# A change to a kernel

A Trainium2 kernel in Tile for eight cores. Each change is traced through the code before it is run; then its result is given, and at the end why.

## The inputs

From the reference program:

~~~python
kernel_name = 'mk_adj_ffn_d1_adj_r2_f2d2fd'
~~~

The reference program's inputs, by name, type and shape, before any split over the cores:

~~~text
x: bfloat16 [10000, 128]
adj: bfloat16 [10000, 10000]
L0_gnn_item_feat: bfloat16 [10000, 128]
L0_gnn_W_item: bfloat16 [128, 128]
L0_gnn_b_item: bfloat16 [128]
L0_gnn_W_user: bfloat16 [128, 128]
L0_gnn_b_user: bfloat16 [128]
L0_ffn_W_ih: bfloat16 [512, 128]
L0_ffn_W_hh: bfloat16 [512, 128]
L0_ffn_b_ih: bfloat16 [512]
L0_ffn_b_hh: bfloat16 [512]
L0_ffn_W_lin: bfloat16 [2, 128]
L0_ffn_b_lin: bfloat16 [2]
L0_ffn_fw_att: bfloat16 [1, 128]
L0_ffn_bw_att: bfloat16 [1, 128]
~~~

## The kernel

This version passes the check below. Parts that the changes do not touch are left out, as marked.

~~~python
import numpy as np
import ml_dtypes
import concourse.bass as bass
import concourse.tile as tile
from concourse import mybir
from concourse.expressions_rust import smin
from concourse.replica_groups import get_cc_xor_peer_info
ACT = mybir.ActivationFunctionType
ALU = mybir.AluOpType
BF = mybir.dt.bfloat16
F32 = mybir.dt.float32
U32 = mybir.dt.uint32
L = 20
K = 64
BATCH = [(4, 4)] * 3 + [(2, 2)] * 3 + [(1, 2)] * 2
STARTS = [min(63 * r, 436) for r in range(8)]
FIRST = [0] + [1] * 6 + [63 * 6 + 64 - 436]
TOL = 2.0 ** -6
HB = 8
SOFT = 8
GSC = [0.5, 0.5, 1.0, 0.5]
def act(n):
    return 0.055 + 0.00083 * n
def dve(n):
    return 0.07 + 0.00104 * n
def pool(n):
    return 0.12 + 0.0021 * n
class Sched:
    def __init__(self):
        self.free, self.ev, self.res, self.chains = {}, {}, {}, []
        self.end = 0.0
    def add(self, gen, prio, t=0.0):
        c = dict(gen=gen, prio=prio, t=t, eng=None, req=None, dead=False)
        self.chains.append(c)
        self._next(c, None)
    def _next(self, c, val):
        try:
            c["req"] = c["gen"].send(val)
        except StopIteration:
            c["dead"] = True
    def signal(self, key, t=None):
        self.ev[key] = self.end if t is None else t
    def pool(self, name, bufs):
        self.res[name] = dict(bufs=bufs, n=0, rel={})
    def release(self, name, k):
        self.res[name]["rel"][k] = self.end
    def run(self):
        while True:
# ... lines 49 to 92 left out
            self._next(best, None)
def op(eng, cost):
    return ("op", eng, cost)
def wait(key):
    return ("wait", key)
def acq(name, make):
    return ("acq", name, make)
def input_shard_spec():
    return {}
# ... lines 102 to 104 left out
    avg = np.full((128, 128), 1.0 / 128, np.float32)
# ... lines 106 to 109 left out
    ind = np.zeros((8, 4 * K), np.float32)
# ... lines 111 to 114 left out
def kernel(tc, ins, outs):
    nc = tc.nc
    out = outs[0]
    V, S, G, PE, SY = nc.vector, nc.scalar, nc.gpsimd, nc.tensor, nc.sync
# ... lines 119 to 122 left out
    pid = SY.partition_id()
# ... lines 124 to 127 left out
    with ExitStack() as es:
        cst = es.enter_context(tc.sbuf_pool(name="cst", bufs=1))
# ... lines 130 to 134 left out
        E = mybir.EngineType
        fixed = es.enter_context(ExitStack())
        fixed.enter_context(tc.manual_schedule(engines={E.PE, E.DVE, E.Activation, E.Pool, E.SP}))
        NEWT = V
        pida = G.partition_id()
        pidx2 = G.snap(pida, min_val=0, max_val=7)
        N = L * K
        I32 = mybir.dt.int32
        feat = ins["L0_gnn_item_feat"]
        sq = cst.tile([128, 384], BF, name="sq")
        S.dma_start(out=sq[:], in_=t_sq[:, :])
        wnat = cst.tile([128, 10, 128], BF, name="wnat")
        S.dma_start(out=wnat[:, 0, :], in_=ins["L0_gnn_W_item"][:, :])
        xr = cst.tile([128, 10, 128], BF, name="xr")
        SY.dma_start(out=xr[:], in_=ins["x"][bass.ds(row0, K * L), :].rearrange("(p j) d -> p j d", j=10))
        bi = cst.tile([128, 128], BF, name="bi")
        S.dma_start(out=bi[:], in_=ins["L0_gnn_b_item"][:].partition_broadcast(128))
        Fr = big.tile([128, 40, 256], BF, name="Fr")
# ... lines 153 to 161 left out
        bu8 = cst.tile([128, 1], BF, name="bu8")
        G.dma_start(out=bu8[:], in_=ins["L0_gnn_b_user"][:].unsqueeze(1))
        zero = cst.tile([128, 512], BF, name="zero")
        V.memset(zero[:], 0.0)
        brow = cst.tile([128, 128], BF, name="brow")
        V.memset(brow[:], 0.0)
        G.dma_start(out=brow[0:4, :], in_=ins["L0_ffn_b_ih"][:].rearrange("(j p) -> j p", j=4))
        G.dma_start(out=brow[4:8, :], in_=ins["L0_ffn_b_hh"][:].rearrange("(j p) -> j p", j=4))
        ind_f = cst.tile([8, 4 * K], F32, name="ind_f")
        G.dma_start(out=ind_f[:], in_=t_ind[:, :])
        late = cst.tile([128, 8], BF, name="late")
        G.dma_start(out=late[:, 0:2], in_=ins["L0_ffn_W_lin"][:, :].rearrange("l h -> h l"))
        G.dma_start(out=late[:, 2:3], in_=ins["L0_ffn_fw_att"][:, :].rearrange("o h -> h o"))
        G.dma_start(out=late[:, 3:4], in_=ins["L0_ffn_bw_att"][:, :].rearrange("o h -> h o"))
        G.dma_start(out=late[:, 4:6], in_=ins["L0_ffn_b_lin"][:].partition_broadcast(128))
# ... lines 177 to 198 left out
        SY.dma_start(out=wnat[:, 1, :], in_=ins["L0_gnn_W_user"][:, :])
        SY.dma_start(out=wnat[:, 2:6, :], in_=ins["L0_ffn_W_ih"][:, :].rearrange("(j p) d -> p j d", p=128))
        SY.dma_start(out=wnat[:, 6:10, :], in_=ins["L0_ffn_W_hh"][:, :].rearrange("(j p) d -> p j d", p=128))
        core = cst.tile([128, 8], F32, name="core")
        G.dma_start(out=core[:], in_=t_core[bass.ds(pidx2, 1), 0:8].squeeze(0).partition_broadcast(128))
        maskf = cst.tile([128, K], F32, name="maskf")
        G.dma_start(out=maskf[:], in_=t_core[bass.ds(pidx2, 1), 8:8 + K].squeeze(0).partition_broadcast(128))
        idb, cen, avg = sq[:, 0:128], sq[:, 128:256], sq[:, 256:384]
        bi4 = cst.tile([128, 512], BF, name="bi4")
        for j in range(4):
            S.copy(bi4[:, 128 * j:128 * j + 128], bi[:])
        idft = cst.tile([128, 128], F32, name="idf")
        G.tensor_copy(idft[:], idb)
        idf = idft[:]
        onf = cst.tile([128, 128], F32, name="onf")
        V.memset(onf[:], 1.0)
        hE = cst.tile([128, K + 1], BF, name="hE")
        V.memset(hE[:], 0.0)
        CE = cst.tile([128, K + 1], F32, name="CE")
        V.memset(CE[:], 0.0)
        wl = cst.tile([128, 2, 128], BF, name="wl")
        V.memset(wl[:], 1.0)
        G1 = [cst.tile([128, 4 * K], F32, name=f"gp{i}") for i in range(2)]
        V.memset(G1[0][:, 3 * K:4 * K], 0.0)
        wT = cst.tile([128, 10, 128], BF, name="wT")
        sd = Sched()
        for nm, b in (("m", 2), ("acc", 2), ("zA", 2), ("zB", 2), ("ft", 3), ("raw", 4), ("rawl", 2), ("tr", 3), ("w", 1)):
            sd.pool(nm, b)
        psm = lambda n, dt=F32: acq("m", lambda: ps_m.tile([128, n], dt, name="m"))
        zt = lambda nm, n: acq(nm, lambda: ps_z.tile([128, n], F32, name=nm))
        for h in range(4):
            sd.signal(("F", h), 13.2 + 2.0 * h)
        hS = big.tile([128, 80, 128], BF, name="hS")
        xT = cst.tile([128, N], BF, name="xT")
        xhu = cst.tile([128, N], BF, name="xhu")
        fts = {}
        def weight(j):
            p, k = yield psm(128, BF)
            yield op("PE", 0.07)
            PE.transpose(p[:], wnat[:, j, :], idb)
            yield op("Activation", 0.17)
            S.activation(wT[:, j, :], p[:], ACT.Copy, scale=1.0 if j < 2 else GSC[j - 2] if j < 6 else 0.5 * GSC[j - 6])
            sd.release("m", k)
            sd.signal(("w", j))
        def featT(par):
            for c4 in range(par, 20, 2):
                yield wait(("F", c4 // 5))
                ft, kf = yield acq("ft", lambda: wrk.tile([128, 512], BF, name="ft", bufs=3))
                nm = "acc" if par else "m"
                p, k = yield acq(nm, lambda: (ps_a if par else ps_m).tile([128, 512], BF, name=nm))
# ... lines 249 to 261 left out
        def featM(par):
            nm = "zB" if par else "zA"
            yield wait(("w", 0))
            for c4 in range(par, 20, 2):
# ... lines 266 to 276 left out
                if late_:
                    yield op("Activation", 0.478)
                    S.copy(o, hp[:])
                else:
                    yield op("DVE", 0.6)
                    V.tensor_tensor(o, hp[:], bi4[:], ALU.add)
                sd.release(nm, k)
                sd.signal(("h", c4))
        vt = cst.tile([128, 4, 10], F32, name="vt")
        mean = cst.tile([128, 10], F32, name="mean")
        xc_ = cst.tile([128, 10, 128], BF, name="xc_")
        x2_ = cst.tile([128, 10, 128], BF, name="x2_")
        wide = lambda a: a.unsqueeze(2).broadcast_to([128, 10, 128])
        def newton(v, y, a, c, cost):
            yield op("DVE", cost)
            V.tensor_scalar(y.bitcast(I32), v.bitcast(I32), -0.5, float(0x5f3759df), ALU.mult, ALU.add)
            for _ in range(2):
                yield op("DVE", cost)
                V.tensor_tensor(a, y, y, ALU.mult)
                yield op("DVE", cost)
                V.scalar_tensor_tensor(c, v, -0.5, a, ALU.mult, ALU.mult)
                yield op("DVE", cost)
                V.scalar_tensor_tensor(y, c, 1.5, y, ALU.add, ALU.mult)
        def stats():
            yield op("DVE", 1.4)
            V.reduce_sum(mean[:], xr[:], axis=mybir.AxisListType.X)
            yield op("DVE", 0.08)
            V.tensor_scalar(mean[:], mean[:], 1.0 / 128, None, ALU.mult)
            yield op("Pool", 2.8)
            G.tensor_tensor(xc_[:], xr[:], wide(mean[:]), ALU.subtract)
            yield op("Pool", 2.8)
            G.tensor_tensor(x2_[:], xc_[:], xc_[:], ALU.mult)
            yield op("DVE", 1.4)
            V.reduce_sum(vt[:, 0, :], x2_[:], axis=mybir.AxisListType.X)
            yield op("DVE", 0.08)
            V.tensor_scalar(vt[:, 0, :], vt[:, 0, :], 1.0 / 128, 1e-5, ALU.mult, ALU.add)
            yield from newton(*(vt[:, i, :] for i in range(4)), 0.08)
            yield op("Pool", 2.8)
            G.tensor_tensor(xc_[:], xc_[:], wide(vt[:, 1, :]), ALU.mult)
            sd.signal("xc")
        def users(src, dst, key):
            for j0 in range(0, 10, 4):
                n = min(4, 10 - j0)
                p, k = yield psm(512, BF)
                yield op("PE", 0.07 * n)
                for j in range(n):
                    PE.transpose(p[:, 128 * j:128 * j + 128], src[:, j0 + j, :], idb)
                for u in range(2):
                    yield op("Activation", act(64 * n))
                    c = K * (10 * u + j0)
                    S.copy(dst[:, c:c + K * n].rearrange("p (j k) -> p j k", k=K),
                           p[:, 0:128 * n].rearrange("p (j k u) -> p u j k", u=2, k=K)[:, u])
                sd.release("m", k)
            sd.signal(key)
        def user_rows():
            yield from users(xr, xT, "xT")
            yield wait("xc")
            yield from users(xc_, xhu, "xhu")
        latef = cst.tile([128, 8], F32, name="latef")
        cc_ = cst.tile([128, 8], F32, name="cc_")
        ind = cst.tile([128, 4 * K], BF, name="ind")
        V.memset(ind[:], 0.0)
        bu = cst.tile([128, 1], F32, name="bu")
        mask = cst.tile([128, K], BF, name="mask")
        dfw = cst.tile([128, 128], BF, name="dfw")
        dinc = cst.tile([128, 128], BF, name="dinc")
        dinf = cst.tile([128, 128], F32, name="dinf")
        coef = cst.tile([128, 8], F32, name="coef")
        def consts():
            for j in range(1, 10):
                yield from weight(j)
            sd.signal("w")
            yield op("Pool", 0.5)
            G.tensor_copy(ind[0:8, :], ind_f[:])
            yield op("Pool", 0.1)
            G.tensor_copy(bu[:], bu8[:])
            sd.signal("ind")
            yield op("Pool", 0.2)
            G.tensor_copy(mask[:], maskf[:])
            yield op("Pool", 0.1)
            G.tensor_copy(latef[:, 0:6], late[:, 0:6])
            for o, a, sc in ((0, (4, 5), 2.0), (1, (2, 3), 0.5)):
                yield op("DVE", 0.1)
                V.tensor_scalar(cc_[:, o:o + 1], latef[:, a[0]:a[0] + 1], latef[:, a[1]:a[1] + 1], sc, ALU.subtract, ALU.mult)
            yield op("DVE", 0.1)
            V.tensor_scalar(cc_[:, 2:3], latef[:, 3:4], 0.5, None, ALU.mult)
            yield op("DVE", 0.1)
            V.tensor_scalar(cc_[:, 3:4], latef[:, 2:3], -0.5, None, ALU.mult)
            for i in range(2):
                yield op("DVE", 0.2)
                V.tensor_scalar(wl[:, i, :], wl[:, i, :], latef[:, i:i + 1], [-1.0, 1.0][i], ALU.mult, ALU.mult)
            yield op("DVE", 0.2)
            V.tensor_scalar(dfw[:], idf, cc_[:, 3:4], None, ALU.mult)
            yield op("DVE", 0.2)
            V.tensor_scalar(dinc[:], idf, cc_[:, 1:2], None, ALU.mult)
            yield op("DVE", 0.2)
            V.tensor_scalar(coef[:], core[:], cc_[:, 1:2], cc_[:, 2:3], ALU.mult, ALU.add)
            yield op("DVE", 0.2)
            V.tensor_scalar(dinf[:], idf, cc_[:, 1:2], None, ALU.mult)
            sd.signal("consts")
        X1p = cst.tile([128, 10, K, 2], BF, name="X1p")
        Hb = cst.tile([128, 10, K, 2], BF, name="Hb")
        W2 = cst.tile([128, 10, K, 2], BF, name="W2")
        In = cst.tile([128, 10, K, 2], BF, name="In")
        tots = cst.tile([128, L], F32, name="tots")
        pre = cst.tile([128, 2], F32, name="pre")
        V.memset(pre[:], 0.0)
        inr = [cst.tile([128, K], F32, name=f"inr{i}") for i in range(2)]
        def at(tl, t, a=0, b=K):
            return tl[:, t % 10, a:b, t // 10]
        xh = cst.tile([128, N], BF, name="xh")
        GA = [cst.tile([128, 128], F32, name=f"ga{i}") for i in range(2)]
        GB = [cst.tile([128, 128], F32, name=f"gb{i}") for i in range(2)]
        hp1 = [cst.tile([128, K], BF, name=f"hp1_{i}") for i in range(2)]
        accs = {}
        def loads():
            T = 22.1
            for i, p in enumerate(pieces):
                nm = "rawl" if p["last"] else "raw"
                p["raw"], p["rk"] = yield acq(nm, lambda: big.tile([128, 5120], BF, name=nm, bufs=2 if p["last"] else 4))
                yield op("SP", 0.0)
                load(p)
                T = max(T, sd.end) + p["tb"] * 64 * 4 * (p["f1"] - p["f0"]) * 2 / 332e3
                sd.signal(("raw", i), T + 1.8)
        def turns():
            unit = 640
            for i, p in enumerate(pieces):
                yield wait(("raw", i))
                p["tr"], p["tk"] = yield acq("tr", lambda: wrk.tile([128, 5120], BF, name="tr", bufs=3))
                for u in range(p["tb"] * p["w"] // unit):
                    yield op("DVE", 0.735)
                    V.transpose(p["tr"][:, 2 * unit * u:2 * unit * (u + 1)].bitcast(U32),
                                p["raw"][:, 2 * unit * u:2 * unit * (u + 1)].bitcast(U32))
                sd.release("rawl" if p["last"] else "raw", p["rk"])
                sd.signal(("tr", i))
        def mms():
            for i, p in enumerate(pieces):
                n = K * p["tb"]
                yield wait(("tr", i))
                if p["f"] == 0:
                    acc, ka = yield acq("acc", lambda: ps_a.tile([128, 256], F32, name="acc"))
# ... lines 418 to 420 left out
                for c in range(p["nb"]):
# ... lines 422 to 424 left out
                    for s in range(2):
                        yield op("PE", 0.131 * n / 256 + 0.004)
                        mv = tr[:, :, 64 * c:64 * c + 64].rearrange("p g (i s) -> p g i s", s=2)[:, :, :, s]
                        PE.matmul(acc[:, 0:n], hS[:, 2 * bl + s, :], mv, start=(p["f"] == 0 and c == 0 and s == 0), stop=False)
                sd.release("tr", p["tk"])
                if p["last"]:
                    yield wait("xhu")
                    yield wait(("w", 1))
                    yield op("PE", 0.131 * n / 256)
                    PE.matmul(acc[:, 0:n], wT[:, 1, :], xhu[:, K * p["t0"]:K * p["t0"] + n], start=False, stop=True)
                    sd.signal(("acc", p["b"]))
        def newton_pool(hv, y, a, m):
            cols = [slice(i, i + 1) for i in range(m)]
            yield op("Pool", 0.15)
            G.tensor_scalar(y.bitcast(I32), hv.bitcast(I32), -0.5, float(0x5f3759df - 2 ** 30 - 2 ** 22), ALU.mult, ALU.add)
            for _ in range(2):
                yield op("Pool", 0.15 * m)
                for c in cols:
                    G.tensor_scalar(a[:, c], y[:, c], y[:, c], hv[:, c], ALU.mult, ALU.mult)
                yield op("Pool", 0.15 * m)
                for c in cols:
                    G.tensor_scalar(y[:, c], a[:, c], 1.5, y[:, c], ALU.add, ALU.mult)
        eps = cst.tile([128, 1], F32, name="eps")
        V.memset(eps[:], -0.5e-5)
        def finish(b):
# ... lines 450 to 453 left out
            sz = f"{n}"
            yield wait("ind")
            yield wait(("acc", b))
            acc, ka = accs[b]
            rl = wrk.tile([128, n], BF, name="rl" + sz)
# ... lines 459 to 466 left out
            s2 = wrk.tile([128, n], BF, name="s2" + sz)
            yield op("Activation", act(n))
            S.activation(s2[:], xc[:], ACT.Square)
            xs = wrk.tile([128, n], F32, name="xs" + sz)
            def centered(k):
                yield op("Activation", act(n))
                S.copy(xs[:], xc[:])
                sd.release("m", k)
                sd.signal(("xs", b))
            sd.add(centered(k), 6, sd.end)
            if n <= 64:
                va, k = yield psm(n)
                yield op("PE", 0.05)
                PE.matmul(va[:], avg, s2[:], start=True, stop=True)
                nt = wrk.tile([128, 4, n], F32, name="ntw")
                v, y, a, c = (nt[:, i, :] for i in range(4))
                yield op("DVE", dve(n))
                V.tensor_scalar(v, va[:], 1e-5, None, ALU.add)
                sd.release("m", k)
                yield from newton(v, y, a, c, dve(n))
# ... lines 487 to 489 left out
            else:
# ... lines 491 to 493 left out
                for i in range(m):
                    PE.matmul(va[:, i:i + 1], s2[:, 128 * i:128 * i + 128], avg[:, 0:1], start=True, stop=True)
                nt = wrk.tile([128, 3, m], F32, name="nt" + sz)
                hv, y, a = (nt[:, i, :] for i in range(3))
                yield op("Activation", 0.15)
                S.activation(hv, va[:], ACT.Identity, bias=eps[:], scale=-0.5)
                sd.release("m", k)
                yield from newton_pool(hv, y, a, m)
                yb = wrk.tile([128, 2, m], BF, name="yb" + sz)
                yield op("Pool", 0.15)
                G.tensor_copy(yb[:, 0, :], y)
                yield op("Pool", 0.18)
                G.tensor_tensor(yb[:, 1, :], y, yb[:, 0, :], ALU.subtract)
                rs, k = yield psm(n)
                yield op("PE", 0.131 * m)
                for i in range(m):
                    for h in range(2):
                        PE.matmul(rs[:, 128 * i:128 * i + 128], yb[:, h, i:i + 1].broadcast_to([128, 128]), idb, start=(h == 0), stop=(h == 1))
                yield wait(("xs", b))
                yield op("DVE", dve(n))
# ... lines 514 to 517 left out
        def keep(rl, t0, tb):
            for t in range(t0, t0 + tb):
                yield op("Pool", 0.27)
                G.tensor_tensor(at(X1p, t), rl[:, K * (t - t0):K * (t - t0) + K], xT[:, K * t:K * t + K], ALU.add)
        zs = {}
        def zpre(ps, nm, o, n):
            yield wait("ind")
            yield wait("w")
            for t in range(L):
                yield wait(("xh", t))
                if ps == 2:
                    yield wait("p1")
                z, k = yield zt(nm, 4 * n)
                zs[ps, nm, t] = z, k
                yield op("PE", 0.132 * n / 64)
                PE.matmul(z[:], brow[:], ind[:].rearrange("p (j k) -> p j k", j=4)[:, :, 0:n], start=True, stop=False, skip_group_check=True)
                for j in range(4):
                    yield op("PE", 0.03 * n / 32)
                    PE.matmul(z[:, j * n:(j + 1) * n], wT[:, 2 + j, :], xh[:, K * t + o:K * t + o + n], start=False, stop=False, skip_group_check=True)
                sd.signal(("z", ps, nm, t))
        def step(ps, nm, t, n, hprev, g, gn_c, hout):
            yield wait(("z", ps, nm, t))
            z, k = zs[ps, nm, t]
            if hprev is not None:
                yield op("PE", 0.12 * n / 32)
                for j in range(4):
                    PE.matmul(z[:, j * n:(j + 1) * n], wT[:, 6 + j, :], hprev, start=False, stop=(j == 3), skip_group_check=True)
            yield op("Activation", act(3 * n))
            S.activation(g[:, 0:3 * n], z[:, 0:3 * n], ACT.Tanh)
            tend = sd.end
            to = wrk.tile([128, n], F32, name="to" + nm)
            yield op("Activation", act(n))
            S.activation(to[:], z[:, 3 * n:4 * n], ACT.Tanh)
            sd.release(nm, k)
            P = wrk.tile([128, 2 * n], F32, name="P" + nm)
            yield op("DVE", dve(2 * n))
            V.scalar_tensor_tensor(P[:], g[:, 0:2 * n], 1.0, g[:, 2 * n:4 * n], ALU.add, ALU.mult)
            yield op("DVE", dve(n))
            V.scalar_tensor_tensor(gn_c, P[:, n:2 * n], 0.5, P[:, 0:n], ALU.mult, ALU.add)
            tcn = wrk.tile([128, n], F32, name="tc" + nm)
            yield op("Activation", act(n) + 0.03)
            S.activation(tcn[:], gn_c, ACT.Tanh, scale=0.5)
            yield op("DVE", dve(n))
            V.scalar_tensor_tensor(hout, to[:], 1.0, tcn[:], ALU.add, ALU.mult)
        onb = cst.tile([128, 128], BF, name="onb")
        V.memset(onb[:], 1.0)
        one = cst.tile([128, 1], F32, name="one")
        V.memset(one[:], 1.0)
        half = cst.tile([128, 1], F32, name="half")
        V.memset(half[:], 0.5)
        def soft_step(t, hprev, g, gn_c, hout):
            yield wait(("z", 1, "zA", t))
            z, k = zs[1, "zA", t]
            if hprev is not None:
                yield op("PE", 0.2)
                for j in range(4):
                    PE.matmul(z[:, j * K:(j + 1) * K], wT[:, 6 + j, :], hprev, start=False, stop=(j == 3), skip_group_check=True)
            yield op("Activation", act(192))
            S.activation(g[:, 0:3 * K], z[:, 0:3 * K], ACT.Tanh)
            to = wrk.tile([128, K], F32, name="tozA")
            yield op("Activation", 0.11)
            S.activation(g[:, 0:K], g[:, 0:K], ACT.Identity, bias=one[:])
            yield op("Activation", 0.11)
            S.activation(g[:, K:2 * K], g[:, K:2 * K], ACT.Identity, bias=half[:], scale=half[:])
            yield op("Activation", 0.11)
            S.activation(to[:], z[:, 3 * K:4 * K], ACT.Tanh)
            sd.release("zA", k)
            P = wrk.tile([128, 2 * K], F32, name="PzA")
            yield op("Pool", 0.33)
            G.tensor_tensor(P[:], g[:, 0:2 * K], g[:, 2 * K:4 * K], ALU.mult)
            yield op("Pool", 0.26)
            G.tensor_tensor(gn_c, P[:, 0:K], P[:, K:2 * K], ALU.add)
            tcn = wrk.tile([128, K], F32, name="tczA")
            yield op("Activation", 0.14)
            S.activation(tcn[:], gn_c, ACT.Tanh, scale=0.5)
            yield op("Activation", 0.11)
            S.activation(to[:], to[:], ACT.Identity, bias=one[:])
            yield op("Pool", 0.26)
            G.tensor_tensor(hout, to[:], tcn[:], ALU.mult)
        def pass1():
            for t in range(L):
                hprev = None if t == 0 else hp1[(t + 1) % 2][:]
                cn = G1[(t + 1) % 2][:, 3 * K:4 * K] if t < L - 1 else CE[:, 1:K + 1]
                ho = hp1[t % 2][:] if t < L - 1 else hE[:, 1:K + 1]
                if t < SOFT:
                    yield from soft_step(t, hprev, G1[t % 2], cn, ho)
                else:
                    yield from step(1, "zA", t, K, hprev, G1[t % 2], cn, ho)
            sd.signal("p1")
            yield op("DVE", 0.1)
            V.tensor_copy(GA[0][:, 96:128], CE[:, 0:32])
            yield op("DVE", 0.1)
            V.tensor_copy(GB[0][:, 96:128], CE[:, 32:64])
            sd.signal("p2")
        CF = cst.tile([128, K], F32, name="CF")
        def pass2(nm, GX, o):
            yield wait("p2")
            for t in range(L):
                hprev = hE[:, o:o + 32] if t == 0 else at(Hb, t - 1, o, o + 32)
                gn = GX[(t + 1) % 2][:, 96:128] if t < L - 1 else CF[:, o:o + 32]
                yield from step(2, nm, t, 32, hprev, GX[t % 2], gn, at(Hb, t, o, o + 32))
                sd.signal(("H", nm, t))
        def gates():
            yield wait("consts")
            for t in range(L):
                yield wait(("H", "zA", t))
                yield wait(("H", "zB", t))
                d, k = yield acq("acc", lambda: ps_a.tile([128, K], F32, name="acc"))
                yield op("PE", 0.15)
                PE.matmul(d[:], avg, mask[:], start=True, stop=False)
                PE.matmul(d[:], wl[:, 1, :], at(Hb, t), start=False, stop=False)
                PE.matmul(d[:], wl[:, 0, :], at(Hb, t), start=False, stop=True)
                yield op("DVE", 0.2)
                V.scalar_tensor_tensor(at(W2, t), d[:], cc_[:, 0:1], at(Hb, t), ALU.is_gt, ALU.mult, accum_out=tots[:, t:t + 1])
                sd.release("acc", k)
                if t == L - 1:
                    yield op("DVE", 0.09)
                    V.reduce_sum(pre[:, 0:1], tots[:], axis=mybir.AxisListType.X)
                if t == 0:
                    yield op("Pool", 0.2)
                    G.tensor_copy(inr[0][:], at(W2, 0))
                elif t < L - 1:
                    yield op("Pool", 0.26)
                    G.tensor_tensor(inr[t % 2][:], inr[(t + 1) % 2][:], at(W2, t), ALU.add)
                else:
                    yield op("DVE", 0.14)
                    V.tensor_tensor(inr[t % 2][:], inr[(t + 1) % 2][:], at(W2, t), ALU.add)
                sd.signal(("inr", t))
                yield op("Pool", 0.2)
                G.tensor_copy(at(In, t), inr[t % 2][:])
                sd.signal(("In", t))
        GROUPS = [(0, 4), (4, 4), (8, 2)]
        pos = []
        sc = cst.tile([128, K], F32, name="sc")
        cl = cst.tile([128, K, 2], F32, name="cl")
        V.memset(sc[:, 0:1], 0.0)
        pr = lambda tl: tl.rearrange("p k u -> p (k u)")
        def rows():
            yield wait("consts")
            for j0, n in GROUPS:
                for j in range(j0, j0 + n):
                    yield wait(("In", 10 + j))
                    if j == j0:
                        if j0 < 8:
                            po, _ = yield psm(512)
                        else:
                            po, _ = yield acq("acc", lambda: ps_a.tile([128, 256], F32, name="acc"))
                        pos.append(po)
                        yield op("PE", 0.27)
                        PE.matmul(po[:], avg, zero[:, 0:128 * n], start=True, stop=False, skip_group_check=True)
                    o = po[:, 128 * (j - j0):128 * (j - j0) + 128]
                    for src, w in ((X1p, idb), (Hb, idb), (W2, dfw[:]), (In, dinc[:])):
                        yield op("PE", 0.07)
                        PE.matmul(o, pr(src[:, j]), w, start=False, stop=(src is In and j == j0 + n - 1), skip_group_check=True)
        def totals():
            yield wait(("inr", L - 1))
            last = inr[(L - 1) % 2]
            yield op("DVE", 0.18)
            V.tensor_tensor_scan(sc[:, 1:K], last[:, 0:K - 1], last[:, 0:K - 1], 0.0, ALU.add, ALU.bypass)
            yield op("DVE", 0.2)
            V.tensor_copy(cl[:], sc[:].unsqueeze(2).broadcast_to([128, K, 2]))
            con, _ = yield zt("zA", 128)
            yield op("PE", 0.85)
            PE.matmul(con[:], pr(cl[:]), dinf[:], start=True, stop=False)
            pos.append(con)
        def serial(far):
            xa = lambda r, h: far[h][:, r, :].rearrange("p (t k) -> p t k", k=K)
            x1a = lambda r, h: far[2 + h][:, r, :].rearrange("p (j k u) -> p j k u", k=K, u=2)
            bases = [wrk.tile([128, 2, 10, K, 2], F32, name=f"base{i}", tag="tr", bufs=3) for i in range(3)]
            bases.append(big.tile([128, 2, 10, K, 2], F32, name="base3", tag="rawl", bufs=2))
            h = wrk.tile([128, 1], BF, name="sh", bufs=1)
            V.memset(h[:], 0.0)
            g = wrk.tile([128, 4], F32, name="sg", bufs=1)
            V.memset(g[:], 0.0)
            run = wrk.tile([128, 1], F32, name="srun", bufs=1)
            V.memset(run[:], 0.0)
            for r in range(8):
                base = bases[r // 2][:, r % 2]
                with tc.For_i(FIRST[r], K, 1) as k:
                    xc = wrk.tile([128, L], BF, name="sxc", bufs=1)
                    x1c = wrk.tile([128, L], BF, name="sx1c", bufs=1)
                    for i in range(2):
                        V.tensor_copy(xc[:, 10 * i:10 * i + 10], xa(r, i)[:, :, bass.ds(k, 1)].rearrange("p t o -> p (t o)"))
                        V.tensor_copy(x1c[:].rearrange("p (u j) -> p j u", u=2)[:, 5 * i:5 * i + 5, :].unsqueeze(2),
                                      x1a(r, i)[:, :, bass.ds(k, 1), :])
                    z = ps_z.tile([128, 4 * L], F32, name="zA")
                    PE.matmul(z[:], brow[:], ind[:].rearrange("p (j k) -> p j k", j=4)[:, :, 0:L], start=True, stop=False, skip_group_check=True)
                    for j in range(4):
                        PE.matmul(z[:, L * j:L * j + L], wT[:, 2 + j, :], xc[:], start=False, stop=False, skip_group_check=True)
                    zt_ = z[:].rearrange("p (j t) -> p t j", j=4)
                    hc = wrk.tile([128, L], BF, name="shc", bufs=1)
                    for t in range(L):
                        hp = h[:] if t == 0 else hc[:, t - 1:t]
                        for j in range(4):
                            PE.matmul(z[:, L * j + t:L * j + t + 1], wT[:, 6 + j, :], hp, start=False, stop=(j == 3), skip_group_check=True)
                        S.activation(g[:, 0:3], zt_[:, t, 0:3], ACT.Tanh)
                        so = wrk.tile([128, 1], F32, name="so", bufs=1)
                        S.activation(so[:], zt_[:, t, 3:4], ACT.Tanh)
                        sp = wrk.tile([128, 2], F32, name="sp", bufs=1)
                        V.scalar_tensor_tensor(sp[:], g[:, 0:2], 1.0, g[:, 2:4], ALU.add, ALU.mult)
                        V.scalar_tensor_tensor(g[:, 3:4], sp[:, 1:2], 0.5, sp[:, 0:1], ALU.mult, ALU.add)
                        stc = wrk.tile([128, 1], F32, name="stc", bufs=1)
                        S.activation(stc[:], g[:, 3:4], ACT.Tanh, scale=0.5)
                        V.scalar_tensor_tensor(hc[:, t:t + 1], so[:], 1.0, stc[:], ALU.add, ALU.mult)
                    V.tensor_copy(h[:], hc[:, L - 1:L])
                    d = ps_a.tile([128, L], F32, name="acc")
                    PE.matmul(d[:], wl[:, 1, :], hc[:], start=True, stop=False)
                    PE.matmul(d[:], wl[:, 0, :], hc[:], start=False, stop=True)
                    w2 = wrk.tile([128, L], F32, name="sw2", bufs=1)
                    V.scalar_tensor_tensor(w2[:], d[:], cc_[:, 0:1], hc[:], ALU.is_gt, ALU.mult)
                    inc = wrk.tile([128, L], F32, name="sinc", bufs=1)
                    V.tensor_tensor_scan(inc[:], w2[:], w2[:], run[:], ALU.add, ALU.bypass)
                    V.tensor_copy(run[:], inc[:, L - 1:L])
                    b = wrk.tile([128, L], F32, name="sb", bufs=1)
                    V.scalar_tensor_tensor(b[:], w2[:], cc_[:, 3:4], hc[:], ALU.mult, ALU.add)
                    V.scalar_tensor_tensor(b[:], inc[:], cc_[:, 1:2], b[:], ALU.mult, ALU.add)
                    V.tensor_tensor(b[:], b[:], x1c[:], ALU.add)
                    V.tensor_copy(base[:, :, bass.ds(k, 1), :], b[:].rearrange("p (u j) -> p j u", u=2).unsqueeze(2))
            V.tensor_tensor(run[:], run[:], cc_[:, 2:3], ALU.mult)
            for r in range(8):
                base = bases[r // 2][:, r % 2]
                F = FIRST[r]
                V.tensor_scalar(base[:, :, F:K, :], base[:, :, F:K, :], run[:], None, ALU.add)
                for j in range(10):
                    p = ps_m.tile([128, 128], F32, name="m")
                    PE.matmul(p[0:128 - 2 * F, :], base[:, j, F:K, :].rearrange("p k u -> p (k u)"), idf, start=True, stop=True)
                    ob = wrk.tile([128, 128], BF, name="sob")
                    S.copy(ob[0:128 - 2 * F, :], p[0:128 - 2 * F, :])
                    dst = out[(STARTS[r] + F) * L:(STARTS[r] + K) * L, :].rearrange("(p j) d -> p j d", j=10)
                    G.dma_start(out=dst[:, j, :], in_=ob[0:128 - 2 * F, :])
        every = cst.tile([128, 8, 2], F32, name="every")
        oks = cst.tile([128, 8, 2], F32, name="oks")
        ok = cst.tile([128, 2], F32, name="ok")
        V.memset(ok[:], 0.0)
        dd = cst.tile([128, 128], F32, name="dd")
        ces = ExitStack()
        net = {}
        def meet():
            yield wait("p2")
            yield op("Pool", 0.1)
            net["allo"] = big.tile([128, 8, 1280], BF, name="allo", tag="Fr")
            far = [big.tile([128, 8, 640], BF, name=f"far{i}", tag="raw", bufs=4) for i in range(4)]
            net["far"] = far
            cc = ces.enter_context(tc.collective(replica_groups=[list(range(8))], sems=10,
                                                 shared_outs=[every[:], oks[:], net["allo"][:]] + [f[:] for f in far]))
            net["cc"] = cc
            x1f = X1p[:].rearrange("p j k u -> p (j k u)")
            for f, src in zip(far, (xh[:, 0:640], xh[:, 640:1280], x1f[:, 0:640], x1f[:, 640:1280])):
                yield op("Pool", 0.1)
                cc.remote_dma_broadcast_einops(f[:], src, remote_sem=cc.sems[8], repeat="R p f -> S p R f")
            yield op("Pool", 0.1)
            cc.wait_inc(cc.sems[8], 64, acquire=[f[:] for f in far])
        def w0():
            p, k = yield zt("zA", 512)
            yield op("PE", 2.6)
            for _ in range(6):
                PE.matmul(p[:], zero[:, 0:128], zero[:], start=True, stop=True)
            sd.release("zA", k)
            yield from weight(0)
        sd.add(w0(), 5, 10.0)
# ... lines 778 to 786 left out
        for b in range(len(BATCH)):
            sd.add(finish(b), 7)
        sd.add(zpre(1, "zA", 0, K), 6)
        sd.add(pass1(), 8)
        sd.add(zpre(2, "zA", 0, 32), 5)
        sd.add(zpre(2, "zB", 32, 32), 5)
        sd.add(pass2("zA", GA, 0), 8)
        sd.add(pass2("zB", GB, 32), 8)
        sd.add(gates(), 4)
        sd.add(rows(), 2)
        sd.add(totals(), 7)
        sd.add(meet(), 1)
        sd.run()
        cc, allo = net["cc"], net["allo"]
        cc.remote_dma_broadcast_einops(every[:], pre[:], remote_sem=cc.sems[7], repeat="R p f -> S p R f")
        cc.wait_inc(cc.sems[7], 16, acquire=[every[:]])
        mk = cst.tile([128, 8], F32, name="mk")
        st = cst.tile([128, 1], F32, name="st")
        V.scalar_tensor_tensor(mk[:], every[:, :, 0], 1.0, coef[:], ALU.mult, ALU.mult, accum_out=st[:])
        dst_ = cst.tile([128, 128], F32, name="dst_")
        V.tensor_scalar(dst_[:], idf, st[:], None, ALU.mult)
        V.tensor_tensor(dd[:, 0:K], at(Hb, L - 1), hE[:, 1:K + 1], ALU.subtract)
        V.tensor_tensor(dd[:, K:2 * K], CF[:], CE[:, 1:K + 1], ALU.subtract)
        V.scalar_tensor_tensor(dd[:], dd[:], 1.0, dd[:], ALU.mult, ALU.mult)
        V.scalar_tensor_tensor(dd[:], dd[:], TOL * TOL, onf[:], ALU.is_le, ALU.mult, accum_out=ok[:, 0:1])
        con = pos[3]
        PE.matmul(con[:], onf[:], dst_[:], start=False, stop=True)
        cons = cst.tile([128, 128], F32, name="cons")
        S.copy(cons[:], con[:])
        osb = cst.tile([128, 10, 128], BF, name="osb")
        for g, (j0, n) in enumerate(GROUPS):
            V.tensor_tensor(osb[:, j0:j0 + n, :], pos[g][:, 0:128 * n].rearrange("p (j d) -> p j d", j=n),
                            cons[:].unsqueeze(1).broadcast_to([128, n, 128]), ALU.add)
        cc.remote_dma_broadcast_einops(oks[:], ok[:], remote_sem=cc.sems[9], repeat="R p f -> S p R f")
        cc.wait_inc(cc.sems[9], 16, acquire=[oks[:]])
        for arm in tc.SwitchCoreId([E.Pool], n=128):
            r = arm.logical % 8
            if r:
                to = get_cc_xor_peer_info(arm.logical, r)
                cc.remote_dma(allo[:, r, :], osb[:].rearrange("p a d -> p (a d)"), remote_sem=cc.sems[r - 1], pid=to.peer_pid,
                              routing_id=to.peer_routing_id, dma_engine_mask=to.peer_dma_mask)
            else:
                cc.wait_entry_barrier(synchronizes=[])
                for q in range(1, 8):
                    n = bin(get_cc_xor_peer_info(arm.logical + q, q).peer_dma_mask).count("1")
                    cc.wait_inc(cc.sems[q - 1], n, acquire=[allo[:, q, :]])
        V.scalar_tensor_tensor(mk[:], oks[:, :, 0], 127.5, onf[:, 0:8], ALU.is_ge, ALU.mult, accum_out=st[:])
        al = ps_m.tile([1, 1], F32, name="m")
        PE.matmul(al[:], st[:], onf[:, 0:1], start=True, stop=True)
        r0 = cst.tile([1, 1], F32, name="r0")
        V.tensor_scalar(r0[:], core[0:1, 0:1], -1.0, 1.0, ALU.mult, ALU.add)
        bad = cst.tile([1, 1], I32, name="bad")
        V.tensor_scalar(bad[:], al[:], 1023.5, r0[:], ALU.is_lt, ALU.mult)
        ces.close()
        with tc.If(pid == 0):
            for r in (0, 1, 2, 4, 5, 6, 3, 7):
                dst = out[STARTS[r] * L:(STARTS[r] + K) * L, :].rearrange("(p j) d -> p (j d)", j=10)
                src = allo[:, r, :] if r else osb[:].rearrange("p a d -> p (a d)")
                SY.dma_start(out=dst[2 * FIRST[r]:128], in_=src[2 * FIRST[r]:128])
        redo = nc.values_load(bad[0:1, 0:1], min_val=0, max_val=1)
        fixed.close()
        with tc.If(redo != 0):
            serial(net["far"])
~~~

## The check

Each version is built for the chip and then run in the instruction-level simulator with its race detector on. The run must end, and the outputs must be finite and agree with the reference within bounds. A version can fail by a data race, a semaphore race, a deadlock, NaN or inf, wrong values, a read of memory that it has not written, or a refusal by the build. The simulator fills memory that was never written with NaN and refuses most reads of bytes that still belong to an earlier tile. Tile gives a tile its slot at its first write; tiles of one tag take their slots in the order in which the code first writes them, while other ready work may be reordered; a deadlock over slots is found when the kernel is built.

## Change 1, to the kernel above

~~~diff
--- before.py
+++ after.py
@@ -340,7 +340,6 @@
         mask = cst.tile([128, K], BF, name="mask")
         dfw = cst.tile([128, 128], BF, name="dfw")
         dinc = cst.tile([128, 128], BF, name="dinc")
-        dinf = cst.tile([128, 128], F32, name="dinf")
         coef = cst.tile([128, 8], F32, name="coef")
         def consts():
             for j in range(1, 10):
@@ -371,8 +370,6 @@
             V.tensor_scalar(dinc[:], idf, cc_[:, 1:2], None, ALU.mult)
             yield op("DVE", 0.2)
             V.tensor_scalar(coef[:], core[:], cc_[:, 1:2], cc_[:, 2:3], ALU.mult, ALU.add)
-            yield op("DVE", 0.2)
-            V.tensor_scalar(dinf[:], idf, cc_[:, 1:2], None, ALU.mult)
             sd.signal("consts")
         X1p = cst.tile([128, 10, K, 2], BF, name="X1p")
         Hb = cst.tile([128, 10, K, 2], BF, name="Hb")
@@ -527,13 +524,17 @@
                 yield wait(("xh", t))
                 if ps == 2:
                     yield wait("p1")
-                z, k = yield zt(nm, 4 * n)
+                z, k = yield zt(nm, 4 * n if ps == 1 else 8 * n)
                 zs[ps, nm, t] = z, k
                 yield op("PE", 0.132 * n / 64)
                 PE.matmul(z[:], brow[:], ind[:].rearrange("p (j k) -> p j k", j=4)[:, :, 0:n], start=True, stop=False, skip_group_check=True)
                 for j in range(4):
                     yield op("PE", 0.03 * n / 32)
                     PE.matmul(z[:, j * n:(j + 1) * n], wT[:, 2 + j, :], xh[:, K * t + o:K * t + o + n], start=False, stop=False, skip_group_check=True)
+                if ps == 2:
+                    yield op("PE", 0.11)
+                    for _ in range(2):
+                        PE.matmul(z[:, 4 * n:8 * n], avg, zero[:, 0:4 * n], start=False, stop=False, skip_group_check=True)
                 sd.signal(("z", ps, nm, t))
         def step(ps, nm, t, n, hprev, g, gn_c, hout):
             yield wait(("z", ps, nm, t))
@@ -628,11 +629,9 @@
                 PE.matmul(d[:], wl[:, 1, :], at(Hb, t), start=False, stop=False)
                 PE.matmul(d[:], wl[:, 0, :], at(Hb, t), start=False, stop=True)
                 yield op("DVE", 0.2)
-                V.scalar_tensor_tensor(at(W2, t), d[:], cc_[:, 0:1], at(Hb, t), ALU.is_gt, ALU.mult, accum_out=tots[:, t:t + 1])
+                V.scalar_tensor_tensor(at(W2, t), d[:], cc_[:, 0:1], at(Hb, t), ALU.is_gt, ALU.mult,
+                                       accum_out=tots[:, t:t + 1] if t < L - 1 else pre[:, 1:2])
                 sd.release("acc", k)
-                if t == L - 1:
-                    yield op("DVE", 0.09)
-                    V.reduce_sum(pre[:, 0:1], tots[:], axis=mybir.AxisListType.X)
                 if t == 0:
                     yield op("Pool", 0.2)
                     G.tensor_copy(inr[0][:], at(W2, 0))
@@ -643,13 +642,19 @@
                     yield op("DVE", 0.14)
                     V.tensor_tensor(inr[t % 2][:], inr[(t + 1) % 2][:], at(W2, t), ALU.add)
                 sd.signal(("inr", t))
-                yield op("Pool", 0.2)
-                G.tensor_copy(at(In, t), inr[t % 2][:])
+                if t < L - 1:
+                    yield op("Pool", 0.2)
+                    G.tensor_copy(at(In, t), inr[t % 2][:])
+                else:
+                    yield op("Activation", 0.11)
+                    S.copy(at(In, t), inr[t % 2][:])
+                if t == L - 2:
+                    yield op("DVE", 0.09)
+                    V.reduce_sum(pre[:, 0:1], tots[:, 0:L - 1], axis=mybir.AxisListType.X)
                 sd.signal(("In", t))
         GROUPS = [(0, 4), (4, 4), (8, 2)]
         pos = []
         sc = cst.tile([128, K], F32, name="sc")
-        cl = cst.tile([128, K, 2], F32, name="cl")
         V.memset(sc[:, 0:1], 0.0)
         pr = lambda tl: tl.rearrange("p k u -> p (k u)")
         def rows():
@@ -668,18 +673,12 @@
                     o = po[:, 128 * (j - j0):128 * (j - j0) + 128]
                     for src, w in ((X1p, idb), (Hb, idb), (W2, dfw[:]), (In, dinc[:])):
                         yield op("PE", 0.07)
-                        PE.matmul(o, pr(src[:, j]), w, start=False, stop=(src is In and j == j0 + n - 1), skip_group_check=True)
+                        PE.matmul(o, pr(src[:, j]), w, start=False, stop=False, skip_group_check=True)
         def totals():
             yield wait(("inr", L - 1))
             last = inr[(L - 1) % 2]
             yield op("DVE", 0.18)
             V.tensor_tensor_scan(sc[:, 1:K], last[:, 0:K - 1], last[:, 0:K - 1], 0.0, ALU.add, ALU.bypass)
-            yield op("DVE", 0.2)
-            V.tensor_copy(cl[:], sc[:].unsqueeze(2).broadcast_to([128, K, 2]))
-            con, _ = yield zt("zA", 128)
-            yield op("PE", 0.85)
-            PE.matmul(con[:], pr(cl[:]), dinf[:], start=True, stop=False)
-            pos.append(con)
         def serial(far):
             xa = lambda r, h: far[h][:, r, :].rearrange("p (t k) -> p t k", k=K)
             x1a = lambda r, h: far[2 + h][:, r, :].rearrange("p (j k u) -> p j k u", k=K, u=2)
@@ -800,37 +799,45 @@
         cc, allo = net["cc"], net["allo"]
         cc.remote_dma_broadcast_einops(every[:], pre[:], remote_sem=cc.sems[7], repeat="R p f -> S p R f")
         cc.wait_inc(cc.sems[7], 16, acquire=[every[:]])
-        mk = cst.tile([128, 8], F32, name="mk")
+        V.tensor_tensor(dd[:, K:2 * K], CF[:], CE[:, 1:K + 1], ALU.subtract)
+        V.tensor_tensor(dd[:, 0:K], at(Hb, L - 1), hE[:, 1:K + 1], ALU.subtract)
+        V.scalar_tensor_tensor(dd[:], dd[:], 1.0, dd[:], ALU.mult, ALU.mult)
+        mk = cst.tile([128, 8, 2], F32, name="mk")
         st = cst.tile([128, 1], F32, name="st")
-        V.scalar_tensor_tensor(mk[:], every[:, :, 0], 1.0, coef[:], ALU.mult, ALU.mult, accum_out=st[:])
-        dst_ = cst.tile([128, 128], F32, name="dst_")
-        V.tensor_scalar(dst_[:], idf, st[:], None, ALU.mult)
-        V.tensor_tensor(dd[:, 0:K], at(Hb, L - 1), hE[:, 1:K + 1], ALU.subtract)
-        V.tensor_tensor(dd[:, K:2 * K], CF[:], CE[:, 1:K + 1], ALU.subtract)
-        V.scalar_tensor_tensor(dd[:], dd[:], 1.0, dd[:], ALU.mult, ALU.mult)
+        V.scalar_tensor_tensor(mk[:], every[:], 1.0, coef[:].unsqueeze(2).broadcast_to([128, 8, 2]), ALU.mult, ALU.mult, accum_out=st[:])
+        cf = cst.tile([128, K], F32, name="cf")
+        hi = cst.tile([128, K, 2], BF, name="hi")
+        lo = cst.tile([128, K, 2], BF, name="lo")
+        two = lambda a: a.unsqueeze(2).broadcast_to([128, K, 2])
+        V.tensor_scalar(hi[:], two(sc[:]), cc_[:, 1:2], st[:], ALU.mult, ALU.add)
+        S.activation(cf[:], sc[:], ACT.Identity, bias=st[:], scale=cc_[:, 1:2])
+        V.tensor_tensor(lo[:], two(cf[:]), hi[:], ALU.subtract)
         V.scalar_tensor_tensor(dd[:], dd[:], TOL * TOL, onf[:], ALU.is_le, ALU.mult, accum_out=ok[:, 0:1])
-        con = pos[3]
-        PE.matmul(con[:], onf[:], dst_[:], start=False, stop=True)
-        cons = cst.tile([128, 128], F32, name="cons")
-        S.copy(cons[:], con[:])
         osb = cst.tile([128, 10, 128], BF, name="osb")
-        for g, (j0, n) in enumerate(GROUPS):
-            V.tensor_tensor(osb[:, j0:j0 + n, :], pos[g][:, 0:128 * n].rearrange("p (j d) -> p j d", j=n),
-                            cons[:].unsqueeze(1).broadcast_to([128, n, 128]), ALU.add)
+        for _ in range(4):
+            PE.matmul(pos[0][:], avg, zero[:], start=False, stop=False, skip_group_check=True)
+        for g, w in ((0, hi), (1, hi), (0, lo), (1, lo), (2, hi), (2, lo)):
+            n = GROUPS[g][1]
+            PE.matmul(pos[g][:, 0:128 * n], pr(w[:]), idb.unsqueeze(1).broadcast_to([128, n, 128]), start=False, stop=(w is lo), skip_group_check=True)
+        for g, eng in ((0, S.copy), (1, V.tensor_copy), (2, S.copy)):
+            j0, n = GROUPS[g]
+            eng(osb[:, j0:j0 + n, :].rearrange("p j d -> p (j d)"), pos[g][:, 0:128 * n])
+        PARTS = [(0, 10)]
         cc.remote_dma_broadcast_einops(oks[:], ok[:], remote_sem=cc.sems[9], repeat="R p f -> S p R f")
         cc.wait_inc(cc.sems[9], 16, acquire=[oks[:]])
         for arm in tc.SwitchCoreId([E.Pool], n=128):
             r = arm.logical % 8
             if r:
                 to = get_cc_xor_peer_info(arm.logical, r)
-                cc.remote_dma(allo[:, r, :], osb[:].rearrange("p a d -> p (a d)"), remote_sem=cc.sems[r - 1], pid=to.peer_pid,
-                              routing_id=to.peer_routing_id, dma_engine_mask=to.peer_dma_mask)
+                for a, b in PARTS:
+                    cc.remote_dma(allo[:, r, 128 * a:128 * b], osb[:, a:b, :].rearrange("p a d -> p (a d)"), remote_sem=cc.sems[r - 1],
+                                  pid=to.peer_pid, routing_id=to.peer_routing_id, dma_engine_mask=to.peer_dma_mask)
             else:
                 cc.wait_entry_barrier(synchronizes=[])
                 for q in range(1, 8):
                     n = bin(get_cc_xor_peer_info(arm.logical + q, q).peer_dma_mask).count("1")
-                    cc.wait_inc(cc.sems[q - 1], n, acquire=[allo[:, q, :]])
-        V.scalar_tensor_tensor(mk[:], oks[:, :, 0], 127.5, onf[:, 0:8], ALU.is_ge, ALU.mult, accum_out=st[:])
+                    cc.wait_inc(cc.sems[q - 1], len(PARTS) * n, acquire=[allo[:, q, :]])
+        V.scalar_tensor_tensor(mk[:, :, 0], oks[:, :, 0], 127.5, onf[:, 0:8], ALU.is_ge, ALU.mult, accum_out=st[:])
         al = ps_m.tile([1, 1], F32, name="m")
         PE.matmul(al[:], st[:], onf[:, 0:1], start=True, stop=True)
         r0 = cst.tile([1, 1], F32, name="r0")
@@ -842,7 +849,8 @@
             for r in (0, 1, 2, 4, 5, 6, 3, 7):
                 dst = out[STARTS[r] * L:(STARTS[r] + K) * L, :].rearrange("(p j) d -> p (j d)", j=10)
                 src = allo[:, r, :] if r else osb[:].rearrange("p a d -> p (a d)")
-                SY.dma_start(out=dst[2 * FIRST[r]:128], in_=src[2 * FIRST[r]:128])
+                for a, b in [(0, 10)] if r else PARTS:
+                    SY.dma_start(out=dst[2 * FIRST[r]:128, 128 * a:128 * b], in_=src[2 * FIRST[r]:128, 128 * a:128 * b])
         redo = nc.values_load(bad[0:1, 0:1], min_val=0, max_val=1)
         fixed.close()
         with tc.If(redo != 0):
~~~

### Trace

1. The hunks, in order.
 - The tile `dinf` and its DVE write in `consts` go.
 - `zpre`: the z tile is `8 * n` wide for `ps == 2`, and two PE matmuls of `zero` go to columns `4 * n:8 * n` (tags zA, zB).
 - `gates`: the last `accum_out` goes to `pre[:, 1:2]`; `reduce_sum` into `pre[:, 0:1]` moves to t = L-2 over 19 columns; the last `In` copy moves from Pool to ACT.
 - `cl` goes; the `rows` matmuls all have `stop=False`; `totals` ends after the scan, so `con` and `pos[3]` go.
 - Tail: `mk` becomes [128, 8, 2] and `coef` is broadcast over it; `dd` lines are reordered; `cf`, `hi`, `lo` are new; four zero matmuls go to `pos[0]`, six matmuls add hi and lo to the pos banks, and three copies fill `osb`.
 - `PARTS = [(0, 10)]` enters the remote DMA, the wait count and the output DMA; the `oks` reduction writes `mk[:, :, 0]`.

2. `dinf` was read only by `PE.matmul(con[:], pr(cl[:]), dinf[:], ...)`, and that line goes with it. `cl` was read only there too. `sd.signal("consts")` remains, after `coef`. `idf` and `cc_[:, 1:2]` still have readers. No printed line is left with an undefined name.

3. z in pass 2. n = 32, so the tile is [128, 256] fp32, 1024 bytes, inside one 2 KiB bank. Tag zA already holds 256 columns in pass 1 and 512 in `w0`, so that slot does not grow; a zB tile is padded to a bank. The added write is `z[:, 128:256]` from `zero[:, 0:128]`, with `avg` as a bf16 [128, 128] stationary operand.
 Question: with `start=False` on columns that the opening `brow` matmul did not write, is stale data accumulated? The opening matmul has `start=True` on columns 0:128. The Trainium skill's PSUM page states that such a matmul clears the bits of the whole 2 KiB bank on the quadrants written, here all four. The first junk matmul therefore overwrites with 0 and the second adds 0. Nobody reads columns 128:256: `step` reads `z[:, 0:3 * n]` and `z[:, 3 * n:4 * n]`. The bits of columns 0:128 are untouched, so the partial gate sums keep accumulating.

4. Order around that write. The junk precedes `sd.signal(("z", ps, nm, t))`, and `step` issues the `hprev` matmuls only after `yield wait(("z", ps, nm, t))`. In pass 2 `hprev` is never None: at t = 0 it is `hE[:, o:o + 32]`, at t = 10 and t = 19 a slice of `Hb`. ACT's tanh depends on those later matmuls, and the Trainium skill says MATMULs complete in program order. So PE no longer writes the bank when ACT reads it. The slot is released after the `to` tanh, as before, and the next tile's writes are ordered by Tile.

5. `gates` by hand.
 - t = 0: accum into `tots[:, 0:1]`, Pool copies `inr[0]`, Pool writes In.
 - t = 9: `tots[:, 9:10]`, `inr[1] = inr[0] + W2`, Pool writes `In[:, 9, :, 0]`.
 - t = 18: `tots[:, 18:19]` is written, then `V.reduce_sum(pre[:, 0:1], tots[:, 0:L - 1])` reads columns 0 to 18, all written by then.
 - t = 19: the accumulator goes to `pre[:, 1:2]`; `tots[:, 19]` is neither written nor read.
 Does accum_out add to what is there? `tots` has no memset in the printed lines and `st` has none, yet both were used as plain results, so the output is a fresh sum; the memset of `pre` to 0 makes either reading give the same value. The two columns together equal the old total.

6. The last In copy: `S.copy(at(In, t), inr[t % 2][:])` reads `inr[1]`, which DVE wrote in the same iteration, through a Tile dependency. It writes `In[:, 9, :, 1]`, interleaved with the Pool bytes of t = 9 but not overlapping them. This is SBUF, so the narrow-write rule of PSUM does not apply. `rows` waits on `("In", 19)`, signalled after the copy is traced. ACT waits only for DVE work that precedes it; no wait in the other direction is added.

7. `totals` ends after writing `sc[:, 1:64]`; `sc[:, 0:1]` is memset to 0. One zA acquisition disappears, which can only relax slots. `pos` now receives exactly three entries from `rows`: two of tag m and one of acc, indexed 0 to 2. No `pos[3]` remains.

8. The sum. `every[:]` is [128, 8, 2], filled by the broadcast of both `pre` columns and waited with `cc.wait_inc(cc.sems[7], 16, acquire=[every[:]])`. The old code read column 0 only; column 1 was transferred too. `coef[:].unsqueeze(2).broadcast_to([128, 8, 2])` matches, so `st` = sum over r of coef[r] * (pre0 + pre1), the old value.

9. The constant. Before, con[(k u), d] = sc[d, k] * cc1[d] + st[d], through `dinf` and `dst_`. Now `hi[d, k, u]` is bf16 of that expression; `cf` is the same expression in fp32 on ACT with [128, 1] pointers for scale and bias; and `lo = cf - hi` in bf16. Matmul: stationary `pr(w[:])` is [128 d, 128 ku], moving `idb` broadcast is [128, n, 128], so out[ku, j, d'] = w[d', ku], the same orientation as the pos rows.
 Is precision lost? hi plus lo carries about 16 bits and the sums are fp32 in PSUM, followed by one rounding into bf16 `osb`. Both pointer scalars of the tensor_scalar are fp32, so they have the same dtype, as the Vector engine page requires. All SBUF inputs start at partition 0.

10. PSUM groups in the tail. Each pos bank was opened by `start=True` over its used columns (512, 512, 256), so every later `start=False` matmul accumulates. The four `zero` matmuls on `pos[0]` add 0. Sequence: hi0, hi1, lo0, lo1, hi2, lo2; in each bank lo is last, with `stop=True`, and the copies follow. The moving size is 512, 512 and 256 fp32 outputs, each one bank. ACT copies `pos[0]` while PE may still write `pos[2]`: these are different live tiles and thus different banks. DVE reads `pos[1]`, another bank. `osb` columns 0:4, 4:8 and 8:10 are all written before the DMA reads them.

11. `st` is reused by the `oks` reduction. Its readers `hi` (DVE) and `cf` (ACT) precede it in the code, and Tile tracks the ACT read before the overwrite. `mk[:, :, 0]` is [128, 8], matching `oks[:, :, 0]`. `dd` is still fully written (both halves), squared, compared, and accumulated into `ok[:, 0:1]` before the `oks` broadcast. `al` takes an m slot after the readers of `pos[0]`, which are already in the code above it; those readers wait on nothing after `al`.

12. Collectives: `PARTS` has one entry, so one remote DMA of `allo[:, r, 0:1280]` is sent per arm with nonzero `r`, and `len(PARTS) * n` = n. Semaphores and counts are unchanged. The output DMA covers 0:1280 for every r. Space: `dinf`, `cl`, `dst_` and `cons` free 2048 bytes per partition; `cf`, `hi`, `lo` and the `mk` growth take 800, so the pool shrinks. `_tables`, `finish`, `load` and `run` are partly left out; none of the above turns on their hidden lines.

13. Weighing. No fault followed from any step. The riskiest new access is `z[:, 4 * n:8 * n]` with `start=False`; it is closed by the `brow` matmul with `start=True`, which clears the whole bank, and by the absence of a reader. Next is the hi/lo sum, closed by the matching orientation. The forecast is a pass, with a little doubt left for a builder check on the unusual group flags.

Verdict before the run: it passes the check (chance of passing: 88 in 100).

### Result

The version was refused by the build.

~~~text
AssertionError: matmul output free dimension mismatch: expected 128 (rhs free dimension), but got 256
~~~

## Trying a fix

The message compares a matmul's output width, 256, with its rhs free size, 128. Change 1 makes the z tile `8 * n` wide for `ps == 2`, so with n = 32 it has 256 columns. The opening `PE.matmul(z[:], brow[:], ...)` still names the whole tile, while its rhs `ind[...][:, :, 0:n]` has 4 * 32 = 128 elements. In pass 1 both sides are 256, so there the line still fits. The width line set it off; step 3 of the trace took the opening output for columns 0:128, which the code does not say. The repair has to name only the gate columns, `z[:, 0:4 * n]`, and keep the wide tile for the zero matmuls. The other printed users of this z slice it already, and `serial` has its own `4 * L` tile with a matching rhs.

~~~diff
--- before.py
+++ after.py
@@ -528,5 +528,5 @@
                 zs[ps, nm, t] = z, k
                 yield op("PE", 0.132 * n / 64)
-                PE.matmul(z[:], brow[:], ind[:].rearrange("p (j k) -> p j k", j=4)[:, :, 0:n], start=True, stop=False, skip_group_check=True)
+                PE.matmul(z[:, 0:4 * n], brow[:], ind[:].rearrange("p (j k) -> p j k", j=4)[:, :, 0:n], start=True, stop=False, skip_group_check=True)
                 for j in range(4):
                     yield op("PE", 0.03 * n / 32)
~~~

Output and rhs now both hold 256 elements in pass 1 and 128 in pass 2. The opening start still clears the bits of the whole bank, so the zero matmuls overwrite columns 128:256 and then add 0, and nobody reads them. No tile, count or semaphore changes. What remains is a fault that the early refusal hid, most likely in the new tail: the broadcast `idb` operand or the hi and lo sum. Their shapes agree by hand. Chance of passing: 88 in 100.

The patched version passed the check.

The run confirms that the opening `brow` matmul was the only line the check objected to; the patched version was not run on a chip. The patch cures the fault for the check. It gives up nothing of the change: the wide pass-2 tile and both `zero` matmuls stay, and no wait is added. The printed lines show no other place to mend. The new tail passed with the rest, not by itself.

## Why change 1 failed

The builder's rule, taken from the message, is that a matmul's output, outside FP8 DoubleRow, has as many free elements as its moving operand, however wide the tile behind it is. Before the change the tile was `4 * n` wide in both passes, so the unsliced `z[:]` followed the moving operand by itself. The message names no line, but the patch changes only this one and that version passed.

On a chip. The build refuses this version, so no program exists and nothing reaches a chip.

The trace in hindsight. Step 3 went wrong. It sized the tile rightly as [128, 256], then asked about "columns that the opening `brow` matmul did not write" and stated that this matmul "has `start=True` on columns 0:128". That range fits the moving operand, but the output operand is `z[:]`, all the columns of the tile. Reading both operands of that line at n = 32 shows the mismatch before any run.

Step 13 rests its closing on the same false reading, naming the `brow` matmul as the line that closes the riskiest access. The bank-wide clearing that step 3 cites from the PSUM page is sound, but the matmul it applies to could not be built; in the patched version it writes columns 0:128, as step 3 had assumed.

Step 12's space figure is right: 512 + 512 + 512 + 512 = 2048 bytes freed, and 256 + 256 + 256 + 32 = 800 added.

To carry over. When a change resizes a tile, recompute every unchanged instruction that addresses it as a whole with `[:]`, and compare a matmul's output width with its moving operand's width for each value of the size parameters.
